# A change to a kernel

A Trainium2 kernel in raw Bass. Each change is traced through the code before it is run; then its result is given, and at the end why.

## The inputs

From the reference program:

~~~python
kernel_name = 'mk_adaln_d1_jaxref_r8_4649f5'
~~~

The reference program's inputs, by name, type and shape:

~~~text
L0_attn_x: float32 [4, 512, 256]
L0_attn_attn_norm_w: float32 [256]
L0_attn_ffn_norm_w: float32 [256]
L0_attn_w_qkv: float32 [768, 256]
L0_attn_w_o: float32 [256, 256]
L0_attn_w_up: float32 [1024, 256]
L0_attn_w_down: float32 [256, 512]
L0_ffn_Wg: float32 [704, 256]
L0_ffn_Wu: float32 [704, 256]
L0_ffn_Wd: float32 [256, 704]
L0_ffn_Wr: float32 [8, 256]
L0_ffn_Ag: float32 [8, 16, 256]
L0_ffn_Bg: float32 [8, 704, 16]
L0_ffn_Au: float32 [8, 16, 256]
L0_ffn_Bu: float32 [8, 704, 16]
L0_ffn_Ad: float32 [8, 16, 704]
L0_ffn_Bd: float32 [8, 256, 16]
L0_c: float32 [4, 256]
L0_wmod: float32 [256, 1536]
~~~

## The kernel

This version passes the check below. Parts that the changes do not touch are left out, as marked.

~~~python
from contextlib import ExitStack
import numpy as np
import concourse.bass as bass
from concourse import mybir
ALU = mybir.AluOpType
ACT = mybir.ActivationFunctionType
F32 = mybir.dt.float32
F32R = mybir.dt.float32r
BF16 = mybir.dt.bfloat16
AX_X = mybir.AxisListType.X
P = 128
B, S, D = 4, 512, 256
# ... lines 13 to 19 left out
EPS = 1e-5
# ... lines 21 to 43 left out
    places, at = {}, 0
# ... lines 45 to 72 left out
    pieces, at = [], 0
# ... lines 74 to 92 left out
    def __init__(self, sem, per_row, before=0):
        self.sem, self.per_row, self.before = sem, per_row, before
    def count(self, row, k, ahead=0):
        return row * self.per_row + (self.before + k + ahead * self.per_row)
class Norm:
    def __init__(self, signals, std, rstd, where):
        (self.mean_ready, self.centred, self.sq_ready, self.square_mean, self.std_ready,
         self.rstd_ready, self.rstd_spread, self.scaled, self.shifted, self.rms_normed, self.n_hi_ready,
         self.n_lo_ready) = signals
        self.std, self.rstd, self.where = std, rstd, where
def adaln_kernel(nc, x, smalls, wmod, wsplit, wplain, consts, masks, out):
    with ExitStack() as ctx:
        def sb(name, shape, dt=F32):
            return ctx.enter_context(nc.sbuf_tensor(name, shape, dt))
        def signal(name, per_row, before=0):
            return Signal(ctx.enter_context(nc.semaphore(name)), per_row, before)
        w_hi = sb("w_hi", [P, TAIL + SPLIT_COLS], F32R)
        w_lo = sb("w_lo", [P, TAIL + SPLIT_COLS], F32R)
        w_plain = sb("w_plain", [P, PLAIN_COLS])
        const = sb("const", [P, CONST_COLS])
        mask = sb("mask", [P, 3, P], BF16)
        small = sb("small", [P, 2 * KT + KT * B])
        act_c = sb("act_c", [P, KT * B])
        mod_all = sb("mod_all", [P, 6 * KT, B])
        mod = sb("mod", [P, 6 * KT])
        front_mod = sb("front_mod", [P, 2 * KT])
        gate_tmp = sb("gate_tmp", [P, 2 * KT * B])
        h_next = sb("h_next", [P, KT, S])
        h = sb("h", [P, KT, S])
        n_hi = sb("n_hi", [P, KT, S], F32R)
        n_lo = sb("n_lo", [P, KT, S], F32R)
        q_st = sb("q_st", [P, HEADS // GH, S], F32R)
        with nc.sbuf_tensor("k_f", [P, HEADS // GH, S], F32) as k_f:
            pass
        k_st = sb("k_st", [P, HEADS // GH, S], F32R)
        k_wide = sb("k_wide", [P, 2, GH, P], F32R)
        head_of = sb("head_of", [P, GH])
        head_sums = sb("head_sums", [P, GQ, GH])
        v_ex = sb("v_ex", [P, HALF, P // 4])
        ones_ex = sb("ones_ex", [P, GQ, P // 4])
        arena = sb("arena", [P, 10, S])
        with nc.sbuf_tensor("tile_f", [P, 16, S], F32) as tile_f:
            pass
        arena_r = sb("arena_r", [P, 16, S], F32R)
        logits = sb("logits", [P, S // P, E])
        l_max = sb("l_max", [P, S // P])
        l_sum = sb("l_sum", [P, S // P])
        l_exp = sb("l_exp", [P, S // P, E])
# ... lines 141 to 146 stand in the diff
        def hi_lo(name):
            at = KEPT[name]
            width = SPLIT[name][1] if name in SPLIT else KT * P
            return w_hi[:, at:at + width], w_lo[:, at:at + width]
        def plain(name):
            at, width = PLAIN[name]
            return w_plain[:, at:at + width]
        def con(name):
            at, width = CONST[name]
            return const[:, at:at + width]
        xc = arena[:, 0:2, :]
        sq = arena[:, 2:4, :]
        v_sb = arena[:, 4:6, :].rearrange("p a (b f) -> p (a b) f", b=2)
        ctx_n = arena[:, 6:8, :]
        den_inv = arena[:, 8, 0:P]
        mlp_rstd = arena[:, 4, :]
        gate_scaled = [arena[:, i, :] for i in range(2)]
        hidden = arena[:, 6:10, :]
        silu_out = [arena[:, 2 + i, :] for i in range(2)]
        pair_tmp = [arena[:, 6 + i, :] for i in range(2)]
        out_tiles = arena[:, 6:8, :]
        picks_t = [arena[:, i, :] for i in (0, 1, 8, 9)]
        qk_sb, q_cos, roped = tile_f[:, 0:2, :], tile_f[:, 2:4, :], tile_f[:, 4:6, :]
        prob = [tile_f[:, 8 + 2 * i:10 + 2 * i, :].rearrange("p a s -> p (a s)") for i in range(2)]
        x_res = tile_f[:, 12:14, :]
        wm = arena[:, 4:10, :].rearrange("p a s -> p (a s)")
        stages = [region.rearrange("p a s -> p (a s)") for region in (
            tile_f[:, 8:12, :], tile_f[:, 12:16, :], q_st[:, 4:8, :].bitcast(F32), k_f[:, 4:8, :],
            arena[:, 0:4, :], tile_f[:, 6:8, :])]
        q_ex = [arena_r[:, 4 * i:4 * i + 4, :].rearrange("p g (h s) -> p g h s", h=GH) for i in range(2)]
        q_high, k_high = n_hi, n_lo
        rope_hl = [(arena_r[:, 8 + 2 * i, :], arena_r[:, 9 + 2 * i, :]) for i in range(4)]
        spread_t = [pair_tmp[0], pair_tmp[1], arena[:, 9, :], arena[:, 8, :]]
        lora_tmp = [tile_f[:, i, :] for i in (7, 6, 10, 11)]
        lora_hl = [(arena_r[:, 2 * i, :], arena_r[:, 2 * i + 1, :]) for i in range(4)]
        ff_hl = [(arena_r[:, 8 + 2 * i, :], arena_r[:, 9 + 2 * i, :]) for i in range(4)]
        x_loaded = signal("x_loaded", 16)
        small_loaded = signal("small_loaded", 0)
# ... lines 185 to 190 left out
        ones_set = signal("ones_set", 0)
# ... lines 192 to 200 left out
        front, rest = [Norm(
            [signal(f"{name}_{what}", per_row) for what, per_row in (
                ("mean_ready", 1), ("centred", 1), ("sq_ready", 2), ("square_mean", 2),
                ("std_ready", 2), ("rstd_ready", 2), ("rstd_spread", 2), ("scaled", KT), ("shifted", 1),
                ("rms_normed", KT), ("n_hi_ready", inputs * KT), ("n_lo_ready", inputs * KT))],
            sb(f"{name}_std", [P, S // P]), sb(f"{name}_rstd", [P, S // P]), where)
            for name, inputs, where in (("front", 1, 7), ("rest", 2, 2))]
# ... lines 208 to 218 left out
        stacked = [signal(f"stacked{i}", PARTS * GQ * 16) for i in range(4)]
        v_proj = signal("v_proj", 2)
        v_copied = signal("v_copied", 2)
        high_back = [signal(f"high_back{i}", GQ * 16) for i in range(4)]
        heads_known = signal("heads_known", 0)
        k_spread = signal("k_spread", UNITS)
        q_spread = signal("q_spread", UNITS)
        v_spread = signal("v_spread", UNITS)
        s1_ready = signal("s1_ready", 2 * UNITS)
        max_done = signal("max_done", 2 * UNITS)
        max_t = signal("max_t", UNITS)
        max_rows = signal("max_rows", UNITS)
        s2_ready = signal("s2_ready", 2 * UNITS)
        exp_done = signal("exp_done", 2 * UNITS)
        den_done = signal("den_done", UNITS)
        pv_done = signal("pv_done", 2 * UNITS)
        ctx_done = signal("ctx_done", UNITS)
        o_proj = signal("o_proj", KT)
        x1_ready = signal("x1_ready", KT)
        up_ready = signal("up_ready", MT)
        mlp_rstd_ready = signal("mlp_rstd_ready", 1)
        gate_ready = signal("gate_ready", MT)
        up_silu = signal("up_silu", MT)
        hidden_done = signal("hidden_done", MT)
        down_ready = signal("down_ready", KT)
        residual_ready = signal("residual_ready", KT)
        down_scaled = signal("down_scaled", KT)
        x2_ready = signal("x2_ready", KT)
        route_ready = signal("route_ready", 1)
        l_copied = signal("l_copied", 1)
        l_steps = signal("l_steps", 10)
        l_exp_done = signal("l_exp_done", 1)
        l_second = signal("l_second", 1)
        picked = signal("picked", 4)
        spread = signal("spread", 2)
        weighted = signal("weighted", 2)
        pick_t = signal("pick_t", 4)
        pick_copied = signal("pick_copied", 4)
# ... lines 257 to 262 stand in the diff
        ff_prod = signal("ff_prod", FT * VARIANTS)
        ff_hi = signal("ff_hi", FT * VARIANTS)
        ff_lo = signal("ff_lo", FT * VARIANTS)
        ff_used = signal("ff_used", FT * VARIANTS - 2)
        z_ready = signal("z_ready", 2)
        z_steps = signal("z_steps", 3)
        y_ready = signal("y_ready", 1)
        out_ready = signal("out_ready", 1, before=1)
        stored = signal("stored", 16, before=16)
        fills = [("s1", 0), ("s1", 1), ("t", 0), ("s1", 2), ("s1", 3), ("t", 1)]
        slot_of = dict(zip(fills, (0, 1, 0, 1, 0, 1)))
        for u in range(UNITS):
            for a in range(2):
                fills += [("s2", 2 * u + a)] + ([("s1", 2 * (u + AHEAD) + a)] if u + AHEAD < UNITS else [])
            if u + AHEAD < UNITS:
                fills += [("t", u + AHEAD)]
        for n, what in enumerate(fills[6:]):
            slot_of[what] = (n + 2) % 3
        freed_by = {"s1": max_done, "t": max_rows, "s2": exp_done}
        def slot(fill):
            at = (2, 4, 0)[slot_of[fill]]
            return bank[:, at:at + 2, :]
        def up_bank(m, part):
            return (3, 5, 0, 3)[m] + part
        def mod_ps(where):
            return bank[:, where, 0:6 * KT * B].rearrange("p (c b) -> p c b", b=B)
        def value_places():
            tile, step = P // 4, GH * P // 4 + HD
            flat = v_ex[:].rearrange("p j c -> p (j c)")
            whole = flat[:, 0:(GQ - 1) * step + (GH - 1) * tile + HD]
            return bass.AP(whole.tensor, whole.offset, [whole.ap[0], [step, GQ], [tile, GH], [1, HD]])
        def one_places():
            step = P // 4 + HD
            flat = ones_ex[:].rearrange("p g c -> p (g c)")
            whole = flat[:, 0:(GQ - 1) * step + HD]
            return bass.AP(whole.tensor, whole.offset, [whole.ap[0], [step, GQ], [1, HD]])
        def tile_stacked(engine, row, i, ahead):
            engine.wait_ge(stacked[i].sem, stacked[i].count(row, PARTS * GQ * 16, ahead))
# ... lines 301 to 316 left out
                nc.gpsimd.tensor_tensor(pool_mark[:, 0:1], con("one"), con("one"), ALU.mult)
# ... lines 318 to 320 left out
                nc.gpsimd.tensor_tensor(pool_mark[:, 1:2], con("one"), con("one"), ALU.mult)
# ... lines 322 to 328 left out
        def _(sp):
# ... lines 330 to 354 left out
            sp.wait_ge(front.n_lo_ready.sem, KT)
# ... lines 356 to 399 left out
        def _(pool):
# ... lines 401 to 412 left out
            def spread_keys(row, u, ahead):
                blk, half = u % BLOCKS, u // BLOCKS
                if u in (0, BLOCKS):
                    tile = high_back[2 * half + 1]
                    pool.wait_ge(tile.sem, tile.count(row, GQ * 16, ahead))
                if u >= 2:
                    pool.wait_ge(s1_ready.sem, s1_ready.count(row, 2 * (u - 1), ahead))
                elif ahead:
                    pool.wait_ge(s1_ready.sem, s1_ready.count(row, 2 * UNITS))
                else:
                    pool.wait_ge(high_back[1].sem, GQ * 16)
                nc.gpsimd.tensor_tensor(k_wide[:, u % 2], k_high[:, half, blk * P:(blk + 1) * P].bitcast(F32)
                                        .unsqueeze(1).broadcast_to([P, GH, P]),
                                        head_of[:].unsqueeze(2).broadcast_to([P, GH, P]), ALU.mult)\
                    .then_inc(k_spread.sem, 1)
            def spread_queries(row, u, ahead):
                blk, half = u % BLOCKS, u // BLOCKS
                if u in (0, BLOCKS):
                    tile = stacked[2 * half]
                    pool.wait_ge(tile.sem, tile.count(row, PARTS * GQ * 16, ahead))
                if u >= 2:
                    pool.wait_ge(s2_ready.sem, s2_ready.count(row, 2 * (u - 1)))
                pool.wait_ge(max_rows.sem, max_rows.count(row, u + 1, ahead))
                src = q_st[0:KS, half * GQ:(half + 1) * GQ, blk * P:(blk + 1) * P].bitcast(F32)
                nc.gpsimd.tensor_tensor(q_ex[u % 2][0:KS, :, 0, :], src,
                                        con("head")[0:KS, 0:1].unsqueeze(2).broadcast_to([KS, GQ, P]), ALU.mult)
                for hh in range(1, GH):
                    last = nc.gpsimd.tensor_scalar(q_ex[u % 2][0:KS, :, hh, :], src,
                                                   con("head")[0:KS, hh:hh + 1], 1.0, ALU.mult, ALU.mult)
                last.then_inc(q_spread.sem, 1)
            def spread_values(row, u, ahead):
                blk, half = u % BLOCKS, u // BLOCKS
                if u in (0, 2):
                    pool.wait_ge(v_copied.sem, v_copied.count(row, u // 2 + 1, ahead))
                if u:
                    pool.wait_ge(pv_done.sem, pv_done.count(row, 2 * u))
                elif ahead:
                    pool.wait_ge(pv_done.sem, pv_done.count(row, 2 * UNITS))
                values = v_sb[:, blk, half * P:(half + 1) * P].rearrange("p (g j d) -> p g j d", g=GQ, d=HD)
# ... lines 452 to 457 stand in the diff
            def row_steps(row, last):
# ... lines 459 to 471 stand in the diff
                    pool.wait_ge(rope_lo.sem, rope_lo.count(row, 4, 1))
                    spread_values(row, 0, 1)
                    for u in range(2):
# ... lines 475 to 480 stand in the diff
            pool.wait_ge(ones_set.sem, 2)
            nc.gpsimd.memset(ones_ex[:], 0.0).then_inc(ones_set.sem, 1)
            pool.wait_ge(ones_set.sem, 3)
            nc.gpsimd.memset(one_places(), 1.0).then_inc(ones_set.sem, 1)
            pool.wait_ge(trig_loaded.sem, 16)
            for i in range(3):
                rope_cos(0, i, 0)
            pool.wait_ge(heads_known.sem, 2)
            first_keys()
            rope_cos(0, 3, 0)
            pool.wait_ge(ones_set.sem, 4)
            spread_values(0, 0, 0)
            pool.wait_ge(rope_done.sem, 4)
            spread_queries(0, 0, 0)
            for u in (1, 2):
                spread_keys(0, u, 0)
            pool.wait_ge(chunk_lo[5].sem, 1)
            pool.wait_ge(rope_lo.sem, 4)
# ... lines 499 to 504 stand in the diff
        def _(act):
            act.wait_ge(small_loaded.sem, 16)
            nc.scalar.activation(act_c[:], small[:, 2 * KT:], ACT.Silu).then_inc(cond_ready.sem, 1)
            nc.scalar.preload_act_table(ACT.Sqrt)
            def chunk_high(c):
                at, width = CHUNKS[c]
                act.wait_ge(chunk_loaded[c].sem, 16 * len(chunk_runs(c)))
                nc.scalar.copy(w_hi[:, TAIL + at:TAIL + at + width], stages[c][:, 0:width]).then_inc(chunk_hi[c].sem, 1)
            def high_parts(i):
                half, is_k = i // 2, i % 2
                nc.scalar.copy((k_high if is_k else q_high)[:, half, :], rope_hl[i][0].bitcast(F32))\
                    .then_inc(high_back[i].sem, GQ * 16)
            def squares(norm, n, src):
                for t in range(KT):
                    last = nc.scalar.activation(sq[:, t, :], src[:, t, :], ACT.Square)
                last.then_inc(norm.sq_ready.sem, 1)
            def deviation(norm, row, n, ahead):
                act.wait_ge(norm.square_mean.sem, norm.square_mean.count(row, n + 1, ahead))
                nc.scalar.activation(norm.std[:], bank[:, norm.where, 0:S // P], ACT.Sqrt, bias=eps_col[:])\
                    .then_inc(norm.std_ready.sem, 1)
            def shift(norm, row, ahead, to, src, columns):
                for t in range(KT):
                    act.wait_ge(norm.scaled.sem, norm.scaled.count(row, t + 1, ahead))
                    last = nc.scalar.activation(to[:, t, :], src[:, t, :], ACT.Identity, bias=columns[:, t:t + 1])
                last.then_inc(norm.shifted.sem, 1)
                act.wait_ge(norm.shifted.sem, norm.shifted.count(row, 1, ahead))
            def front_squares(row, n, ahead):
                if n == 0:
                    act.wait_ge(front.centred.sem, front.centred.count(row, 1, ahead))
                else:
                    shift(front, row, ahead, h_next, h_next, front_mod[:, 0:KT])
                squares(front, n, h_next)
            def copy_qk(row, i, ahead):
                act.wait_ge(qk_proj.sem, qk_proj.count(row, i + 1, ahead))
                if i >= 2:
                    act.wait_ge(swapped.sem, swapped.count(row, i - 1, ahead))
                    act.wait_ge(cos_done.sem, cos_done.count(row, i - 1, ahead))
                nc.scalar.copy(qk_sb[:, i % 2, :], bank[:, 3 + i % 2, :]).then_inc(qk_copied.sem, 1)
# ... lines 543 to 556 left out
                                         bias=mod[:, 3 * KT + t:3 * KT + t + 1]).then_inc(rest.n_hi_ready.sem, 1)
            def second_norm_shift(row):
                for t in range(KT):
                    act.wait_ge(rest.n_lo_ready.sem, rest.n_lo_ready.count(row, KT + t + 1))
                    last = nc.scalar.activation(xc[:, t, :], xc[:, t, :], ACT.Identity,
                                                bias=mod[:, 3 * KT + t:3 * KT + t + 1])
                last.then_inc(rest.shifted.sem, 1)
            def front_projections(row):
                rms_highs(front, row, 1)
                copy_qk(row, 0, 1)
                nc.scalar.preload_act_table(ACT.Sqrt)
                act.wait_ge(rest.centred.sem, rest.centred.count(row, 1))
                squares(rest, 1, xc)
                copy_qk(row, 1, 1)
                deviation(rest, row, 1, 0)
                rope_high(row, 0, 1)
                copy_qk(row, 2, 1)
                act.wait_ge(x2_ready.sem, x2_ready.count(row, KT))
                copy_v(row, 0, 1)
                rope_high(row, 1, 1)
                copy_v(row, 1, 1)
                act.wait_ge(qk_proj.sem, qk_proj.count(row, 4, 1))
                second_norm_highs(row)
                copy_qk(row, 3, 1)
                second_norm_shift(row)
                rope_high(row, 2, 1)
            def max_to_rows(row, u, ahead):
                blk, half = u % BLOCKS, u // BLOCKS
                act.wait_ge(max_t.sem, max_t.count(row, u + 1, ahead))
                src = slot(("t", u))[MROW:KS, 0, :].rearrange("p (g s) -> p g s", s=P)
                nc.scalar.copy(q_st[MROW:KS, half * GQ:(half + 1) * GQ, blk * P:(blk + 1) * P], src)\
                    .then_inc(max_rows.sem, 1)
            def tails_stacked():
                act.wait_ge(chunk_hi[5].sem, 1)
                act.wait_ge(chunk_lo[5].sem, 1)
                for name, width in (("wd", D), ("ad", E * R)):
                    at = KEPT[name] + (FT - 1) * width
                    nc.scalar.copy(w_lo[TAIL:P, at:at + width], w_hi[0:TAIL, at:at + width].bitcast(F32))\
# ... lines 595 to 602 stand in the diff
                        if n >= 2:
                            act.wait_ge(pv_done.sem, pv_done.count(row, n - 1))
                        nc.scalar.activation(prob[a], slot(("s2", n)).rearrange("p a s -> p (a s)"),
                                             ACT.Exp, scale=SCALE).then_inc(exp_done.sem, 1)
                    if u == 0:
                        act.wait_ge(out_ready.sem, out_ready.count(row, 0))
                        act.wait_ge(front.shifted.sem, front.shifted.count(row, 1))
                        nc.scalar.copy(h[:], h_next[:]).then_inc(h_moved.sem, 1)
                    if u + AHEAD < UNITS:
                        max_to_rows(row, u + AHEAD, 0)
                    if row == 0:
                        if u == 0:
                            chunk_high(LATE_CHUNK)
                        elif u == 1:
                            act.wait_ge(rope_hi.sem, 4)
                            high_parts(2)
                            high_parts(3)
                        elif u == 2:
# ... lines 621 to 628 stand in the diff
                    nc.scalar.activation(n_hi[:, t, :], h[:, t, :], ACT.Identity, scale=small[:, KT + t:KT + t + 1])\
                        .then_inc(rest.n_hi_ready.sem, 1)
                squares(rest, 0, h)
                deviation(rest, row, 0, 0)
                nc.scalar.preload_act_table(ACT.Silu)
                act.wait_ge(rest.rstd_spread.sem, rest.rstd_spread.count(row, 1))
                nc.scalar.copy(mlp_rstd, bank[:, rest.where, :]).then_inc(mlp_rstd_ready.sem, 1)
                for m in range(MT):
                    act.wait_ge(gate_ready.sem, gate_ready.count(row, m + 1))
                    if m >= 2:
                        act.wait_ge(hidden_done.sem, hidden_done.count(row, m - 1))
                    nc.scalar.activation(silu_out[m % 2], gate_scaled[m % 2], ACT.Silu).then_inc(up_silu.sem, 1)
                if last:
                    nc.scalar.preload_act_table(ACT.Sqrt)
                    act.wait_ge(rest.centred.sem, rest.centred.count(row, 1))
                    squares(rest, 1, xc)
                    deviation(rest, row, 1, 0)
                    second_norm_highs(row)
                    second_norm_shift(row)
                else:
                    front_projections(row)
                act.wait_ge(l_steps.sem, l_steps.count(row, 2))
                nc.scalar.activation(l_exp[:], l_exp[:], ACT.Exp).then_inc(l_exp_done.sem, 1)
                nc.scalar.preload_act_table(ACT.Silu)
                if not last:
                    rope_high(row, 3, 1)
                def gate_silu(n):
                    m, v = FF_STEPS[n]
                    width = FF_TILES[m][1]
                    act.wait_ge(gu_ready.sem, gu_ready.count(row, n + 1))
                    if n >= 2:
                        act.wait_ge(ff_prod.sem, ff_prod.count(row, n - 1))
                    nc.scalar.activation(silu_out[n % 2][0:width], bank[0:width, 2 + 2 * (m % 2), :], ACT.Silu)\
                        .then_inc(ff_silu.sem, 1)
                def product_high(j):
                    width = FF_TILES[FF_STEPS[j][0]][1]
                    act.wait_ge(ff_prod.sem, ff_prod.count(row, j + 1))
                    if j >= 4:
# ... lines 667 to 713 left out
            deviation(front, 0, 0, 0)
            chunk_high(0)
            front_squares(0, 1, 0)
            deviation(front, 0, 1, 0)
# ... lines 718 to 723 left out
            rms_highs(front, 0, 0)
# ... lines 725 to 749 left out
        def _(dve):
            nc.vector.memset(eps_col[:], EPS).then_inc(zeroed.sem, 1)
# ... lines 752 to 755 left out
            def head_columns():
                dve.wait_ge(const_loaded.sem, 16)
                nc.vector.tensor_reduce(head_sums[:], con("ident").rearrange("p (g h d) -> p g h d", h=GH, d=HD),
                                        AX_X, ALU.add).then_inc(heads_known.sem, 1)
                dve.wait_ge(heads_known.sem, 1)
                nc.vector.tensor_reduce(head_of[:], head_sums[:].rearrange("p g h -> p h g"), AX_X, ALU.add)\
                    .then_inc(heads_known.sem, 1)
            def front_columns():
# ... lines 764 to 768 left out
                nc.vector.tensor_scalar(part, part, 1.0, None, ALU.add).then_inc(mod_steps.sem, 1)
# ... lines 770 to 774 left out
            def other_columns():
                dve.wait_ge(mod_steps.sem, 3)
                part = mod_all[:, 4 * KT:5 * KT, :]
                nc.vector.tensor_scalar(part, part, 1.0, None, ALU.add).then_inc(mod_steps.sem, 1)
                for n, c in enumerate((2, 5)):
# ... lines 780 to 786 left out
                    dve.wait_ge(mod_steps.sem, 7 + 4 * n)
                    nc.vector.scalar_tensor_tensor(part, sign, -1.0, part, ALU.add, ALU.mult).then_inc(mod_steps.sem, 1)
                dve.wait_ge(mod_steps.sem, 12)
            def chunk_low(c):
                at, width = CHUNKS[c]
                dve.wait_ge(chunk_hi[c].sem, 1)
                cols = slice(TAIL + at, TAIL + at + width)
                nc.vector.tensor_tensor(w_lo[:, cols], stages[c][:, 0:width], w_hi[:, cols].bitcast(F32),
                                        ALU.subtract).then_inc(chunk_lo[c].sem, 1)
            def chunk_low_half(k):
                dve.wait_ge(chunk_hi[1].sem, k + 1)
                at = TAIL + CHUNKS[1][0] + k * 2 * S
                cols = slice(at, at + 2 * S)
                last = nc.vector.tensor_tensor(w_lo[:, cols], stages[1][:, k * 2 * S:(k + 1) * 2 * S],
                                               w_hi[:, cols].bitcast(F32), ALU.subtract)
                if k:
                    last.then_inc(chunk_lo[1].sem, 1)
            def centre(norm, row, ahead, to, src):
                dve.wait_ge(norm.mean_ready.sem, norm.mean_ready.count(row, 1, ahead))
                for t in range(KT):
                    last = nc.vector.tensor_tensor(to[:, t, :], src[:, t, :], bank[:, norm.where, :], ALU.subtract)
                last.then_inc(norm.centred.sem, 1)
            def inverse(norm, row, n, ahead):
                dve.wait_ge(norm.std_ready.sem, norm.std_ready.count(row, n + 1, ahead))
                nc.vector.reciprocal(norm.rstd[:], norm.std[:]).then_inc(norm.rstd_ready.sem, 1)
            def scale(norm, row, n, ahead, to, src, columns, done):
                dve.wait_ge(norm.rstd_spread.sem, norm.rstd_spread.count(row, n + 1, ahead))
                for t in range(KT):
                    nc.vector.scalar_tensor_tensor(to[:, t, :], src[:, t, :], columns[:, t:t + 1],
                                                   bank[:, norm.where, :], ALU.mult, ALU.mult).then_inc(done.sem, 1)
            def n_lows(norm, row, n, ahead):
                for t in range(KT):
                    dve.wait_ge(norm.n_hi_ready.sem, norm.n_hi_ready.count(row, n * KT + t + 1, ahead))
                    nc.vector.tensor_tensor(n_lo[:, t, :], xc[:, t, :], n_hi[:, t, :].bitcast(F32), ALU.subtract)\
                        .then_inc(norm.n_lo_ready.sem, 1)
            def second_norm_lows(row):
                for t in range(KT):
                    dve.wait_ge(rest.n_hi_ready.sem, rest.n_hi_ready.count(row, KT + t + 1))
# ... lines 825 to 830 stand in the diff
            def front_scale(row, ahead):
                dve.wait_ge(front_mod_ready.sem, front_mod_ready.count(row, 1, ahead))
                scale(front, row, 0, ahead, h_next, h_next, front_mod[:, KT:2 * KT], front.scaled)
            def front_rms(row, ahead):
                dve.wait_ge(front.shifted.sem, front.shifted.count(row, 1, ahead))
                scale(front, row, 1, ahead, xc, h_next, small[:, 0:KT], front.rms_normed)
                n_lows(front, row, 0, ahead)
            def rope_sin(row, i, ahead):
                dve.wait_ge(swapped.sem, swapped.count(row, i + 1, ahead))
                if i >= 2:
                    dve.wait_ge(rope_lo.sem, rope_lo.count(row, i - 1, ahead))
                nc.vector.tensor_tensor(roped[:, i % 2, :], bank[:, 5 + i % 2, :], con("sin"), ALU.mult)\
                    .then_inc(sin_done.sem, 1)
            def rope_add(row, i, ahead):
                dve.wait_ge(cos_done.sem, cos_done.count(row, i + 1, ahead))
                dve.wait_ge(sin_done.sem, sin_done.count(row, i + 1, ahead))
                nc.vector.tensor_tensor(roped[:, i % 2, :], roped[:, i % 2, :], q_cos[:, i % 2, :], ALU.add)\
                    .then_inc(rope_done.sem, 1)
            def rope_low(row, i, ahead):
                dve.wait_ge(rope_hi.sem, rope_hi.count(row, i + 1, ahead))
                nc.vector.tensor_tensor(rope_hl[i][1], roped[:, i % 2, :], rope_hl[i][0].bitcast(F32),
                                        ALU.subtract).then_inc(rope_lo.sem, 1)
            def front_rope(row):
                centre(rest, row, 0, xc, h)
                rope_sin(row, 0, 1)
                inverse(rest, row, 1, 0)
                rope_add(row, 0, 1)
                scale(rest, row, 1, 0, xc, xc, mod[:, 4 * KT:5 * KT], rest.scaled)
                rope_low(row, 0, 1)
                rope_sin(row, 1, 1)
                rope_add(row, 1, 1)
                rope_low(row, 1, 1)
                second_norm_lows(row)
                rope_sin(row, 2, 1)
                rope_add(row, 2, 1)
                rope_sin(row, 3, 1)
            def unit_max(row, u, ahead):
                if u:
                    dve.wait_ge(max_t.sem, max_t.count(row, u, ahead))
                for a in range(2):
                    n = 2 * u + a
                    dve.wait_ge(s1_ready.sem, s1_ready.count(row, n + 1, ahead))
                    nc.vector.tensor_reduce(neg_max[:, 2 * a:2 * a + 2, MROW:KS],
                                            slot(("s1", n)).rearrange("p a (h s) -> p a h s", s=P),
                                            AX_X, ALU.max, negate=True).then_inc(max_done.sem, 1)
            def row_steps(row, is_last):
                dve.wait_ge(out_ready.sem, out_ready.count(row, 0))
                nc.vector.tensor_copy(mod[:], mod_all[:, :, bass.ds(row, 1)].rearrange("p c b -> p (c b)"))\
                    .then_inc(mod_row.sem, 1)
                def normalise(u):
                    blk, half = u % BLOCKS, u // BLOCKS
                    acc = bank[:, 6, 0:2 * P]
                    dve.wait_ge(pv_done.sem, pv_done.count(row, 2 * u + 2))
                    if u == 0:
                        dve.wait_ge(stored.sem, stored.count(row, 0))
                    else:
                        dve.wait_ge(ctx_done.sem, ctx_done.count(row, u))
                    nc.vector.reciprocal(den_inv, acc[:, P:2 * P]).then_inc(den_done.sem, 1)
                    dve.wait_ge(den_done.sem, den_done.count(row, u + 1))
                    last = nc.vector.tensor_tensor(ctx_n[:, half, blk * P:(blk + 1) * P], acc[:, 0:P], den_inv,
# ... lines 891 to 896 stand in the diff
                        chunk_low((2, LATE_CHUNK)[u])
                    if not is_last:
                        if u == 0:
                            dve.wait_ge(front.shifted.sem, front.shifted.count(row, 1))
# ... lines 901 to 913 stand in the diff
                    nc.vector.tensor_tensor(h[:, t, :], h[:, t, :], bank[:, t, :], ALU.add).then_inc(x1_ready.sem, 1)
                for t in range(KT):
                    dve.wait_ge(x1_ready.sem, x1_ready.count(row, t + 1))
                    dve.wait_ge(rest.n_hi_ready.sem, rest.n_hi_ready.count(row, t + 1))
                    nc.vector.scalar_tensor_tensor(n_lo[:, t, :], h[:, t, :], small[:, KT + t:KT + t + 1],
                                                   n_hi[:, t, :].bitcast(F32), ALU.mult, ALU.subtract)\
                        .then_inc(rest.n_lo_ready.sem, 1)
                inverse(rest, row, 0, 0)
                dve.wait_ge(mlp_rstd_ready.sem, mlp_rstd_ready.count(row, 1))
                def scale_gate(m):
                    dve.wait_ge(up_ready.sem, up_ready.count(row, m + 1))
                    if m >= 2:
                        dve.wait_ge(up_silu.sem, up_silu.count(row, m - 1))
                    nc.vector.tensor_tensor(gate_scaled[m % 2], mlp_rstd, bank[:, up_bank(m, 0), :], ALU.mult)\
                        .then_inc(gate_ready.sem, 1)
                def hidden_tile(m):
                    dve.wait_ge(up_silu.sem, up_silu.count(row, m + 1))
                    nc.vector.tensor_tensor(hidden[:, m, :], silu_out[m % 2], bank[:, up_bank(m, 1), :], ALU.mult)\
                        .then_inc(hidden_done.sem, 1)
                scale_gate(0)
                for m in range(1, MT):
                    scale_gate(m)
                    hidden_tile(m - 1)
                hidden_tile(MT - 1)
                if not is_last:
                    dve.wait_ge(rest.n_lo_ready.sem, rest.n_lo_ready.count(row, KT))
                    front_rms(row, 1)
                dve.wait_ge(res_loaded.sem, res_loaded.count(row, 16))
                dve.wait_ge(mod_row.sem, mod_row.count(row, 1))
                for t in range(KT):
                    nc.vector.scalar_tensor_tensor(x_res[:, t, :], h[:, t, :], mod[:, 2 * KT + t:2 * KT + t + 1],
                                                   x_res[:, t, :], ALU.mult, ALU.add).then_inc(residual_ready.sem, 1)
                for t in range(KT):
                    dve.wait_ge(residual_ready.sem, residual_ready.count(row, t + 1))
                    dve.wait_ge(down_ready.sem, down_ready.count(row, t + 1))
                    nc.vector.scalar_tensor_tensor(h[:, t, :], bank[:, t, :], mod[:, 2 * KT + t:2 * KT + t + 1],
                                                   mlp_rstd, ALU.mult, ALU.mult).then_inc(down_scaled.sem, 1)
                    dve.wait_ge(down_scaled.sem, down_scaled.count(row, t + 1))
                    nc.vector.tensor_tensor(h[:, t, :], h[:, t, :], x_res[:, t, :], ALU.add).then_inc(x2_ready.sem, 1)
                if is_last:
                    centre(rest, row, 0, xc, h)
                    inverse(rest, row, 1, 0)
                    scale(rest, row, 1, 0, xc, xc, mod[:, 4 * KT:5 * KT], rest.scaled)
                    second_norm_lows(row)
                else:
                    dve.wait_ge(front.n_lo_ready.sem, front.n_lo_ready.count(row, KT, 1))
# ... lines 960 to 981 left out
                after(step(nc.vector.tensor_tensor(wide[0], wide[0], wide[1], ALU.add)))
                after(step(nc.vector.tensor_reduce(rank[:], wide[0], AX_X, ALU.add)))
# ... lines 984 to 993 left out
                if not is_last:
                    rope_add(row, 3, 1)
                dve.wait_ge(l_exp_done.sem, l_exp_done.count(row, 1))
                after(step(nc.vector.tensor_reduce(l_sum[:], l_exp[:], AX_X, ALU.add)))
# ... lines 998 to 1004 left out
                if not is_last:
# ... lines 1006 to 1039 left out
                if not is_last:
                    rope_low(row, 3, 1)
                ff_product(1)
                if not is_last:
# ... lines 1044 to 1058 left out
                if not is_last:
# ... lines 1060 to 1065 left out
                nc.vector.tensor_tensor(silu_out[0], silu_out[0], silu_out[1], ALU.add).then_inc(z_steps.sem, 1)
                if not is_last:
                    unit_max(row, 1, 1)
                dve.wait_ge(y_ready.sem, y_ready.count(row, 1))
                for t in range(KT):
                    last = nc.vector.scalar_tensor_tensor(pair_tmp[t], bank[:, 6 + t, :],
                                                          mod[:, 5 * KT + t:5 * KT + t + 1], h[:, t, :],
                                                          ALU.mult, ALU.add)
                last.then_inc(out_ready.sem, 1)
            head_columns()
            centre(front, 0, 0, h_next, h_next)
            front_columns()
            front_modulation(0, 0)
            inverse(front, 0, 0, 0)
# ... lines 1080 to 1083 left out
            inverse(front, 0, 1, 0)
# ... lines 1085 to 1107 left out
        def _(pe):
# ... lines 1109 to 1120 left out
            def mean(norm, row, ahead):
# ... lines 1122 to 1124 left out
                for kt in range(KT):
                    last = nc.tensor.matmul(bank[:, norm.where, :], con("mean"), h_next[:, kt, :],
                                            start=kt == 0, stop=kt == KT - 1)
                last.then_inc(norm.mean_ready.sem, 1)
            def second_mean(row, kt):
                pe.wait_ge(x2_ready.sem, x2_ready.count(row, kt + 1))
                last = nc.tensor.matmul(bank[:, rest.where, :], con("mean"), h[:, kt, :], start=kt == 0,
# ... lines 1132 to 1134 left out
            def mean_squares(norm, row, n, ahead):
                pe.wait_ge(norm.sq_ready.sem, norm.sq_ready.count(row, n + 1, ahead))
                for kt in range(KT):
                    for j in range(S // P):
                        for c in range(0, P, 32):
                            last = nc.tensor.matmul(bank[c:c + 32, norm.where, j:j + 1],
                                                    sq[:, kt, j * P + c:j * P + c + 32], con("mean")[:, 0:1],
                                                    start=kt == j == 0, stop=kt == KT - 1, skip_group_check=True)
                last.then_inc(norm.square_mean.sem, 1)
            def spread_rstd(norm, row, n, ahead):
                pe.wait_ge(norm.rstd_ready.sem, norm.rstd_ready.count(row, n + 1, ahead))
                for j in range(S // P):
                    last = nc.tensor.matmul(bank[:, norm.where, j * P:(j + 1) * P],
                                            norm.rstd[:, j:j + 1].broadcast_to([P, P]), con("ident"),
# ... lines 1149 to 1176 left out
            def front_projections(row):
                def high_ready(kt):
                    pe.wait_ge(front.n_hi_ready.sem, front.n_hi_ready.count(row, kt + 1, 1))
                def low_ready(kt):
                    pe.wait_ge(front.n_lo_ready.sem, front.n_lo_ready.count(row, kt + 1, 1))
# ... lines 1182 to 1239 left out
            def row_steps(row, is_last):
# ... lines 1241 to 1277 left out
                for u in range(UNITS):
# ... lines 1279 to 1286 left out
                    if not is_last:
                        if u == 2:
                            mean(front, row, 1)
                        elif u == 4:
                            mean_squares(front, row, 0, 1)
                        elif u == 5:
                            spread_rstd(front, row, 0, 1)
                        elif u == 7:
                            mean_squares(front, row, 1, 1)
# ... lines 1296 to 1324 left out
                if not is_last:
                    spread_rstd(front, row, 1, 1)
# ... lines 1327 to 1335 left out
                if is_last:
# ... lines 1337 to 1347 left out
                if not is_last:
# ... lines 1349 to 1358 left out
                if not is_last:
# ... lines 1360 to 1386 left out
                if not is_last:
# ... lines 1388 to 1393 left out
                def lora(m, v):
# ... lines 1395 to 1399 left out
                    for i, (name, where) in enumerate(zip(("bg", "bu"), gate_banks[m % 2])):
                        wh, wl = hi_lo(name)
                        ah, al = lora_hl[2 * (v - 1) + i]
                        to = bank[0:width, where, :]
# ... lines 1404 to 1462 left out
                if not is_last:
# ... lines 1464 to 1466 left out
                if not is_last:
# ... lines 1468 to 1471 left out
                if not is_last:
# ... lines 1473 to 1478 left out
            def modulate(columns, where):
                for c in columns:
                    for kt in range(KT):
                        for r in range(0, P, 32):
                            at = kt * 6 * D + c * P + r
                            last = nc.tensor.matmul(mod_ps(where)[r:r + 32, c, :], wm[:, at:at + 32],
# ... lines 1485 to 1487 left out
            mean(front, 0, 0)
# ... lines 1489 to 1491 left out
            mean_squares(front, 0, 0, 0)
            spread_rstd(front, 0, 0, 0)
# ... lines 1494 to 1496 left out
            mean_squares(front, 0, 1, 0)
            spread_rstd(front, 0, 1, 0)
            pe.wait_ge(chunk_lo[0].sem, 1)
            def high_ready(kt):
                pe.wait_ge(front.n_hi_ready.sem, kt + 1)
            def low_ready(kt):
                pe.wait_ge(front.n_lo_ready.sem, kt + 1)
# ... lines 1504 to 1539 left out
def _constants():
# ... lines 1541 to 1543 left out
    sign = np.where(np.arange(HD) < HD // 2, -1.0, 1.0)[:, None]
# ... lines 1545 to 1554 left out
    before = np.tile((np.arange(E)[None, :] < np.arange(E)[:, None]).reshape(1, -1), (P, 1))
# ... lines 1556 to 1559 left out
def kernel(**inputs):
# ... lines 1561 to 1575 left out
    masks = np.stack([np.eye(P), np.where(key > query, MASKED, 0), np.where(key > query, MASKED, 0).T], 1)
# ... lines 1577 to 1595 left out
~~~

## The check

Each version is built for the chip and then run in the instruction-level simulator with its race detector on. The run must end, and the outputs must be finite and agree with the reference within bounds. A version can fail by a data race, a semaphore race, a deadlock, NaN or inf, wrong values, a read of memory that it has not written, or a refusal by the build. The simulator fills memory that was never written with NaN and refuses most reads of bytes that still belong to an earlier tile.

## Change 1, to the kernel above

~~~diff
--- before.py
+++ after.py
@@ -141,6 +141,7 @@
         rank = sb("rank", [P, S // P, E])
         pick = sb("pick", [P, 4, S // P, E])
         eps_col = sb("eps_col", [P, 1])
+        half_down = sb("half_down", [P, S // P])
         neg_max = sb("neg_max", [P, GQ, P])
         pool_mark = sb("pool_mark", [P, 2])
         bank = ctx.enter_context(nc.psum_tensor("bank", [P, 8, S], F32))
@@ -257,6 +258,7 @@
         lora_a = signal("lora_a", 1)
         lora_in = signal("lora_in", 4)
         lora_hi = signal("lora_hi", 4)
+        powers_set = signal("powers_set", 1)
         lora_lo = signal("lora_lo", 4)
         gu_ready = signal("gu_ready", FT * VARIANTS)
         ff_silu = signal("ff_silu", FT * VARIANTS)
@@ -452,6 +454,10 @@
                 nc.gpsimd.tensor_tensor(value_places(), values,
                                         con("one").unsqueeze(2).unsqueeze(3).broadcast_to([P, GQ, GH, HD]),
                                         ALU.mult).then_inc(v_spread.sem, 1)
+            def inverse_root(n, row):
+                pool.wait_ge(front.std_ready.sem, front.std_ready.count(row, n + 1, 1))
+                nc.gpsimd.tensor_tensor(front.rstd[:], front.std[:], half_down[:], ALU.pow)\
+                    .then_inc(front.rstd_ready.sem, 1)
             def unit_begun(row, u, ahead):
                 spread_queries(row, u, ahead)
                 spread_keys(row, u + 2, ahead)
@@ -459,13 +465,15 @@
                 for u in range(UNITS):
                     if u:
                         spread_values(row, u, 0)
+                    if not last and u == 5:
+                        inverse_root(0, row)
                     if 0 < u < UNITS - 1:
                         spread_queries(row, u + 1, 0)
                     if 0 < u < UNITS - 3:
                         spread_keys(row, u + 3, 0)
                 if not last:
+                    inverse_root(1, row)
                     rope_cos(row, 0, 1)
-                if not last:
                     for i in range(1, 4):
                         rope_cos(row, i, 1)
                     stack_tile(nc.gpsimd, row, 3, 1)
@@ -475,6 +483,7 @@
                         spread_keys(row, u, 1)
                     for u in range(2):
                         unit_begun(row, u, 1)
+            nc.gpsimd.memset(half_down[:], -0.5).then_inc(powers_set.sem, 1)
             nc.gpsimd.memset(k_st[MROW:P, 0:4, :].bitcast(F32), 1.0).then_inc(ones_set.sem, 1)
             pool.wait_ge(ones_set.sem, 1)
             nc.gpsimd.memset(v_ex[:], 0.0).then_inc(ones_set.sem, 1)
@@ -499,6 +508,7 @@
             unit_begun(0, 1, 0)
             pool.wait_ge(chunk_lo[3].sem, 1)
             stack_tile(nc.gpsimd, 0, 3, 0)
+            pool.wait_ge(powers_set.sem, 1)
             for row in range(B):
                 row_steps(row, row == B - 1)
         @block.scalar
@@ -595,8 +605,6 @@
                         .then_inc(tail_stacked.sem, 1)
             def row_steps(row, last):
                 for u in range(UNITS):
-                    if not last and u == 5:
-                        deviation(front, row, 0, 1)
                     for a in range(2):
                         n = 2 * u + a
                         act.wait_ge(s2_ready.sem, s2_ready.count(row, n + 1))
@@ -621,8 +629,6 @@
                             tails_stacked()
                     if not last and u in (3, 6):
                         front_squares(row, 0 if u == 3 else 1, 1)
-                if not last:
-                    deviation(front, row, 1, 1)
                 nc.scalar.preload_act_table(ACT.Sqrt)
                 for t in range(KT):
                     act.wait_ge(x1_ready.sem, x1_ready.count(row, t + 1))
@@ -825,6 +831,10 @@
                     nc.vector.scalar_tensor_tensor(n_lo[:, t, :], xc[:, t, :], mod[:, 3 * KT + t:3 * KT + t + 1],
                                                    n_hi[:, t, :].bitcast(F32), ALU.add, ALU.subtract)\
                         .then_inc(rest.n_lo_ready.sem, 1)
+            def variance(n, row):
+                dve.wait_ge(front.square_mean.sem, front.square_mean.count(row, n + 1, 1))
+                nc.vector.tensor_scalar(front.std[:], bank[:, front.where, 0:S // P], EPS, None, ALU.add)\
+                    .then_inc(front.std_ready.sem, 1)
             def front_modulation(row, ahead):
                 nc.vector.tensor_copy(front_mod[:], mod_all[:, 0:2 * KT, bass.ds(row + ahead, 1)]
                                       .rearrange("p c b -> p (c b)")).then_inc(front_mod_ready.sem, 1)
@@ -891,6 +901,8 @@
                                                    ALU.mult)
                     last.then_inc(ctx_done.sem, 1)
                 for u in range(UNITS):
+                    if not is_last and u == 5:
+                        variance(0, row)
                     if u + AHEAD < UNITS:
                         unit_max(row, u + AHEAD, 0)
                     if row == 0 and u < 2:
@@ -901,13 +913,11 @@
                             front_modulation(row, 1)
                         elif u == 3:
                             centre(front, row, 1, h_next, h_next)
-                        elif u == 5:
-                            inverse(front, row, 0, 1)
                         elif u == 6:
                             front_scale(row, 1)
                     normalise(u)
                 if not is_last:
-                    inverse(front, row, 1, 1)
+                    variance(1, row)
                 dve.wait_ge(h_moved.sem, h_moved.count(row, 1))
                 for t in range(KT):
                     dve.wait_ge(o_proj.sem, o_proj.count(row, t + 1))
~~~

### Trace

1. The hunks, in order.
- a. New SBUF tensor `half_down` [128, 4] fp32, 16 bytes per partition.
- b. New semaphore `powers_set`.
- c. New Pool function `inverse_root`: waits `front.std_ready`, reads `front.std` and `half_down`, writes `front.rstd` with `ALU.pow`, increments `front.rstd_ready`.
- d. Pool `row_steps`: `inverse_root(0, row)` at u == 5, `inverse_root(1, row)` before `rope_cos(row, 0, 1)`.
- e. Pool memset of `half_down` to -0.5, then `pool.wait_ge(powers_set.sem, 1)` before the row loop.
- f. ACT loses both `deviation(front, row, n, 1)` calls with their waits on `front.square_mean`.
- g. New DVE function `variance`: waits `front.square_mean`, reads `bank[:, 7, 0:4]`, writes `front.std`, increments `front.std_ready`.
- h. DVE calls `variance` at u == 5 (top of the trip) and after the loop, and loses both `inverse(front, row, n, 1)` calls.

2. Values. Before: ACT wrote sqrt(ms + EPS) and DVE took the reciprocal. After: DVE writes ms + EPS and Pool raises it to -0.5, the same quantity. `half_down` is memset before `powers_set` reaches 1, and Pool waits for 1 before any `inverse_root`, so its first read is covered. `front.std` is written whole by `variance`.

3. Counts. `std_ready`, `rstd_ready` and `square_mean` have per_row 2. The prologue keeps `deviation(front, 0, n, 0)` and `inverse(front, 0, n, 0)`, leaving each at 2. `count(row, n+1, 1)` is 2·row + n + 3: row 0 gives 3 and 4, row 1 gives 5 and 6, row 2 gives 7 and 8, and row 3 makes no call. Each call adds one, so the totals match. The incrementer of `std_ready` changes from ACT to DVE. DVE itself waited for 2 in the prologue's `inverse`, so its increment to 3 follows. For `rstd_ready`, Pool's increment to 3 comes after `square_mean` 3, which PE raises after its wait for `rstd_ready` 2 in `spread_rstd(front, 0, 1, 0)`. No wait can be met by the wrong increment.

4. Engine legality. `variance` takes one PSUM tensor input on DVE and writes SBUF. `inverse_root` has only SBUF operands, as GpSimd requires. On whether GpSimd's `tensor_tensor` accepts `ALU.pow`, the Trainium skill does not say. That stays open and supports no finding.

5. Can the new waits form a cycle? Row 0, n = 0. DVE at the top of u = 5 needs `square_mean` 3, from PE's `mean_squares` at u == 4. That needs `sq_ready` from ACT at u = 3, which needs `centre` from DVE at u = 3, already issued. PE's trip 4 can need `max_done` for unit 4 + AHEAD, which DVE issues in trip 4. Pool at u = 5 blocks on `std_ready` 3 after `spread_values(row, 5, 0)`, which needs `pv_done` 10 (unit 4). DVE reaches u = 5 after `normalise(4)`, also `pv_done` 10. PE's `spread_rstd` at the end of u == 5 needs Pool's increment, and Pool needs nothing of PE's trip u == 5 first. `spread_queries(row, 6, 0)` is now delayed behind it, but `variance` does not depend on it. For n = 1, Pool waits after its last `spread_values`. DVE's `variance(1)` follows the last `normalise` and needs `mean_squares` at u == 7, whose `sq_ready` comes from ACT at u = 6. Lines 1241 to 1286 are left out; the printed lines hold no cycle.

6. Reuse of `front.std` and `front.rstd`. `variance(1)` overwrites `std`, read by `inverse_root(0)`. The chain is `rstd_ready` 3, `spread_rstd`, and DVE's wait on `rstd_spread` in `front_scale` at u == 6. `inverse_root(1)` overwrites `rstd`, read by PE's `spread_rstd` n = 0, and the same `rstd_spread` wait precedes `std_ready` 4. For the next row, `variance(0)` follows `front_rms`, which waits on `rstd_spread` for n = 1. All three hold.

7. Bank 7 against PE. `variance` reads after `square_mean`. The next printed write to bank 7 is `spread_rstd`, behind `rstd_ready`, which follows `std_ready` through Pool. `normalise` reads bank 6 and the slots are banks 0 to 5. No other engine is on bank 7 at that time in the printed lines.

8. The waits removed from ACT. The removed `deviation(front, row, 1, 1)` began with `act.wait_ge(norm.square_mean.sem, ...)` for 4 in row 0. That told ACT that PE had finished `mean_squares(front, row, 1, 1)`, whose matmuls read `sq[:, kt, ...]`. ACT's next write to `sq` is `squares(rest, 0, h)`, a few lines later. Does anything else order PE's read before that write? The loop in between holds `act.wait_ge(x1_ready.sem, x1_ready.count(row, t + 1))`. DVE raises `x1_ready` after `variance(1, row)` has waited on `square_mean` 4, and after its wait on `o_proj`. So PE's read precedes `square_mean` 4, the DVE wait, the add into `h`, `x1_ready`, the ACT wait and the write to `sq`. This is closed for rows 0 to 2. Row 3 had no such call before.

9. The first removed wait, `square_mean` 3 at u == 5. ACT's next `sq` write is `front_squares(row, 1, 1)` at u = 6. It first runs `shift`, with `act.wait_ge(norm.scaled.sem, ...)`. `scaled` comes from `front_scale`, behind `rstd_spread`, `rstd_ready` 3, `std_ready` 3 and `square_mean` 3, so the overwrite of `sq` is ordered. `squares(rest, 0, h)` also overwrites what ACT's own `squares(front, 1)` wrote, and the chain in step 8 passes through `sq_ready`.

10. The waits removed from DVE. `inverse` waited on `std_ready`, which told DVE that ACT had passed the deviation: all ACT work through u = 4 for n = 0, and all of the loop for n = 1. What does DVE touch afterwards that relied on this? In the loop, `normalise(u)` waits on `pv_done`, `unit_max` on `max_t` and `s1_ready`, and `front_scale` on its own signals; its rewrite of `h_next`, read by ACT's squares at u = 3, follows `sq_ready` through `rstd_spread`. After the loop, `h` is guarded by `dve.wait_ge(h_moved.sem, ...)`, and banks 0 and 1 by `o_proj`, while `normalise` of the last unit already implies the last `exp_done` through `pv_done`. `n_lo` aliases `k_high`, written by ACT's `high_parts` at u == 1 in row 0. `variance(1)` follows ACT's `sq_ready` increment at u = 6, and the later wait on `rest.n_hi_ready` precedes the `n_lo` write. The Trainium skill's page "PSUM — Partial Sum Buffer" describes the ScalarE queue as strict FIFO.

11. Neighbours and tables. The Pool instructions beside `inverse_root` touch `v_ex`, `q_ex` and `q_cos`, not its operands. The DVE neighbours of `variance` touch `ctx_n`, `neg_max` and `h`. `preload_act_table(ACT.Sqrt)` still stands before `deviation(rest, row, 0, 0)`. Space grows by one tiny tile and one semaphore.

12. Weighing. No certain fault was found. The riskiest access is ACT's write to `sq` in `squares(rest, 0, h)` after losing its `square_mean` wait, closed by the `x1_ready` wait together with the wait in `variance(1, row)`. The open point is `ALU.pow` on GpSimd, which could be refused at build. The version is expected to pass.

Verdict before the run: it passes the check (chance of passing: 72 in 100).

### Result

The version failed with a data race.

~~~text
RaceCondition: Serialization hazard (Pool instruction with Q7 core 6 writing SBUF partitions 96-111 then Pool instruction with Q7 core 0 writing SBUF partitions 96-111): the earlier instruction is Pool instruction #5 and engine Pool is only synchronized with Pool instructions through #4 when the current instruction issues; two Q7 cores both reading, or both writing, the same 16 SBUF partitions at the same time can corrupt data and hang the Pool engine (seen on trn2 hardware). Make the Pool engine wait for the earlier instruction's completion before it issues the current one.
Earlier instruction:
I-347 :  PL Memset out=[dt.float32@half_down_set:[[4, 128], [1, 4]]] mode=Const constant=3204448256  update:S[powers_set]++1
Current instruction:
I-348 :  PL Memset out=[dt.float32@k_st_set+393216:[[4096, 32], [1, 2048]]] mode=Const constant=1065353216  update:S[ones_set]++1
~~~

## Trying a fix

The earlier instruction, I-347 (Pool #5), is the change's `memset(half_down[:], -0.5)`, raising `powers_set`. The current one, I-348, is the memset of `k_st[MROW:P, 0:4, :]`, whose operand covers 32 partitions from 96. Cores are counted from the operand's start: core 6 writes 96-111 of `half_down`, core 0 writes 96-111 of `k_st`. Different tensors do not help. Pool has waited only for its instructions through #4. The inserted memset set this off; its `powers_set` wait comes only before the row loop. A repair can put that completion before I-348, with the wait directly behind the new memset. The printed Pool operands beside both `inverse_root` calls start at partition 0, as do its own, so the cores match there and need no wait.

~~~diff
--- before.py
+++ after.py
@@ -485,4 +485,5 @@
                         unit_begun(row, u, 1)
             nc.gpsimd.memset(half_down[:], -0.5).then_inc(powers_set.sem, 1)
+            pool.wait_ge(powers_set.sem, 1)
             nc.gpsimd.memset(k_st[MROW:P, 0:4, :].bitcast(F32), 1.0).then_inc(ones_set.sem, 1)
             pool.wait_ge(ones_set.sem, 1)
~~~

The wait makes the `half_down` memset complete before the `k_st` memset issues. `powers_set` has one increment, which depends on nothing later, so the count is reachable and the later wait for 1 stays true. No space is added. The remaining risk is what the early stop hid: `ALU.pow` on Pool, its accuracy, or an order in left-out lines that the removed `deviation` and `inverse` waits supplied. The printed chains look closed, so passing is likely. Chance of passing: 82 in 100.

The patched version passed the check.

The run confirms that one wait between the two memsets cures the fault, and that `ALU.pow` on Pool builds and keeps the outputs within bounds; the patched version was not run on a chip. It gives up only the overlap of these two memsets and takes back nothing of the change. The later `pool.wait_ge(powers_set.sem, 1)` before the row loop is now redundant and harmless. The body of `rope_cos`, which follows `inverse_root(1, row)` on Pool, is left out, so that no wait is needed there rests on the passing run. The printed code shows no other place to mend.

## Why change 1 failed

The deciding rule comes from the message: two Q7 cores must not both write the same 16 partitions at once. The Trainium skill's "GPSIMD Engine Reference" agrees that consecutive Pool instructions are no barrier between cores. Before the change, the instruction in front of the `k_st` memset was one that Pool had already synchronized with, and `pool.wait_ge(ones_set.sem, 1)` fenced the memset behind it. The message reports corruption and hangs from this pattern on trn2; this version on a chip is not run.

The trace in hindsight. No step visited the instruction after the new memset. Step 11 checked neighbours only for the other two additions: "The Pool instructions beside `inverse_root` touch `v_ex`, `q_ex` and `q_cos`, not its operands." Step 2 dealt with the memset only as a producer: "so its first read is covered." The unchecked assumption was that two Pool writes to different tensors need no order.

The printed code gave the warning. The memsets of `k_st`, `v_ex`, `ones_ex` and `one_places()` were chained by waits on `ones_set` at 1, 2 and 3, mostly across different tensors, and the new memset had no wait between it and the `k_st` memset.

The counts in step 3 recount correctly. Step 12 named the wrong riskiest access. The trace named no second fault; its open point, `ALU.pow` on GpSimd, stands unchanged in the patched version, which passed.

To carry over. When a GpSimd compute instruction is inserted, compare the start partition and range of its operands with those of the Pool compute instructions before and after it that no wait separates from it, reads with reads and writes with writes, even on unrelated tensors. Where two ranges share partitions and the start partitions differ, look for a wait between the two that covers the earlier instruction's completion.
